# A change to a kernel

A Trainium2 kernel in raw Bass. Each change is traced through the code before it is run; then its result is given, and at the end why.

## The inputs

The reference program's inputs, by name, type and shape:

~~~text
x: float32 [2, 2048, 512]
ctx_1024: float32 [2, 77, 512]
L0_attn_W_in: float32 [1552, 512]
L0_attn_conv_w: float32 [1536, 4]
L0_attn_conv_b: float32 [1536]
L0_attn_A_param: float32 [16]
L0_attn_dt_bias: float32 [16]
L0_attn_W_out: float32 [512, 512]
L0_xattn_q_w: float32 [512, 512]
L0_xattn_q_b: float32 [512]
L0_xattn_k_w: float32 [512, 512]
L0_xattn_k_b: float32 [512]
L0_xattn_v_w: float32 [512, 512]
L0_xattn_v_b: float32 [512]
L0_xattn_o_w: float32 [512, 512]
L0_xattn_o_b: float32 [512]
L0_ffn_slot_query: float32 [1, 16, 512]
L0_ffn_d_Wq: float32 [512, 512]
L0_ffn_d_Wk: float32 [512, 512]
L0_ffn_d_Wv: float32 [512, 512]
L0_ffn_d_Wo: float32 [512, 512]
L0_ffn_d_bq: float32 [512]
L0_ffn_d_bk: float32 [512]
L0_ffn_d_bv: float32 [512]
L0_ffn_d_bo: float32 [512]
L0_ffn_c_Wq: float32 [512, 512]
L0_ffn_c_Wk: float32 [512, 512]
L0_ffn_c_Wv: float32 [512, 512]
L0_ffn_c_Wo: float32 [512, 512]
L0_ffn_c_bq: float32 [512]
L0_ffn_c_bk: float32 [512]
L0_ffn_c_bv: float32 [512]
L0_ffn_c_bo: float32 [512]
L0_ffn_e_ln_g: float32 [16, 512]
L0_ffn_e_ln_b: float32 [16, 512]
L0_ffn_e_W1: float32 [16, 512, 2048]
L0_ffn_e_b1: float32 [16, 2048]
L0_ffn_e_Wg: float32 [16, 512, 2048]
L0_ffn_e_bg: float32 [16, 2048]
L0_ffn_e_W2: float32 [16, 2048, 512]
L0_ffn_e_b2: float32 [16, 512]
~~~

## The kernel

This version passes the check below. Parts that the changes do not touch are left out, as marked.

~~~python
from contextlib import ExitStack
import concourse.bass as bass
import concourse.mybir as mybir
F32 = mybir.dt.float32
ALU = mybir.AluOpType
ACT = mybir.ActivationFunctionType
AX = mybir.AxisListType
P = 128
BATCH, SEQ, D = 2, 2048, 512
TOKENS = BATCH * SEQ
TILES = TOKENS // P
CHUNKS = SEQ // P
KC = D // P
HEADS = 16
HD = D // HEADS
HG = P // HD
GROUPS = HEADS // HG
# ... lines 18 to 21 left out
CTX = 77
SLOTS = 16
SROWS = HEADS * SLOTS
SM = SROWS // P
EXPERTS = 16
# ... lines 27 to 30 left out
UNIT = 4096
UNITS = 6
FQ = F // 4
def broadcast(ap, shape):
    return ap.broadcast_to(shape)
# ... lines 36 to 50 left out
        self.nc, self.tag, self.stack, self.arena, self.room, self.used, self.taken, self.lends = nc, tag, ExitStack(), arena, room, 0, [], lends
# ... lines 52 to 58 left out
    def sb(self, name, shape):
        size = 1
        for n in shape[1:]:
            size *= n
        if self.arena is not None and self.used + size <= self.room:
            flat = self.arena[0:shape[0], self.used:self.used + size]
            self.used += size
            return shaped(flat, shape)
        return self.stack.enter_context(self.nc.sbuf_tensor(f"{self.tag}_{name}", shape, F32))
    def banks(self, n=8):
        return [self.stack.enter_context(self.nc.psum_tensor(f"{self.tag}_bank{i}", [P, 512], F32)) for i in range(n)]
    def sem(self, name):
        self.taken.append(self.nc.alloc_semaphore(f"{self.tag}_{name}"))
        return self.taken[-1]
    def sems(self, *names):
        return {n: self.sem(n) for n in names}
    def pair(self, name):
        return [self.sem(f"{name}{i}") for i in range(2)]
# ... lines 77 to 82 stand in the diff
class Place:
    def __init__(self, space, at, end):
        self.space, self.at, self.end = space, at, end
    def sb(self, shape):
        size = 1
        for n in shape[1:]:
            size *= n
        flat = self.space[0:shape[0], self.at:self.at + size]
        self.at += size
        assert self.at <= self.end
        return shaped(flat, shape)
def shaped(flat, shape):
    names = "abcd"[:len(shape) - 1]
    dims = dict(zip(names, shape[1:]))
    return flat.rearrange(f"p ({' '.join(names)}) -> p {' '.join(names)}", **dims)
def wait_later(eng, sem, value):
    if not isinstance(value, int) or value > 0:
        eng.wait_ge(sem, value)
# ... lines 101 to 130 left out
        last = nc.scalar.activation(conv[:, m0 + i, :], bank[:, i * BT:(i + 1) * BT], ACT.Identity, bias=convb[:, m0 + i:m0 + i + 1], scale=taps[:, m0 + i, HALO:TAPS])
# ... lines 132 to 155 left out
        last = nc.gpsimd.tensor_tensor(conv, conv, product[:, k, :, :], ALU.add)
# ... lines 157 to 172 left out
def tables_stage(nc, io, hold):
    with Stage(nc, "tab", hold["arena"], PROJ0_AT, lends=True) as st:
# ... lines 175 to 189 left out
        norm = st.sb("norm", [P, HEADS, CHUNKS])
# ... lines 191 to 208 left out
        bank = [hold["score_banks"][:, i, :] for i in range(4)] + [b[:] for b in turns + proj]
# ... lines 210 to 224 left out
        with nc.Block() as block:
# ... lines 226 to 429 left out
            def _(dve):
# ... lines 431 to 443 left out
                for b in range(BATCH):
                    dve.wait_ge(s["v_ready"], b + 1)
                    nc.vector.tensor_tensor(vtok[:, b, :], bank[4 + b][0:CTX, :], vb[:], ALU.add).then_inc(s["vtok_ready"], 1)
# ... lines 447 to 468 left out
                nc.vector.tensor_tensor(norm[:], pos[:, 1, :, :], cume[:, 1, :, :], ALU.mult).then_inc(s["norm_steps"], 1)
                nc.vector.reciprocal(rate[:, 0, :, :].rearrange("p c (h g) -> p c g h", g=GROUPS), by_head(cume[:, 0, :, :])).then_inc(s["tables_done"], 1)
                dve.wait_ge(s["norm_steps"], 2)
                nc.vector.reciprocal(rnorm[:], norm[:]).then_inc(s["norm_steps"], 1)
# ... lines 473 to 487 left out
def norm_stats(nc, sem, x, stats):
    for i in range(len(x)):
        last = nc.vector.bn_stats(stats[:, i, 0:6], x[i])
    last.then_inc(sem, 1)
def norm_factors(nc, dve, sem, first, n, stats):
# ... lines 493 to 497 left out
        last = nc.vector.bn_aggr(stats[:, i, 6:8], stats[:, i, 0:6])
    last.then_inc(sem, 1)
    dve.wait_ge(sem, first + 2)
    nc.vector.tensor_tensor(var, var, stats[:, 0:n, 7:8], ALU.add).then_inc(sem, 1)
# ... lines 502 to 510 left out
        dve.wait_ge(sem, first + 7 + 3 * i)
        last = nc.vector.scalar_tensor_tensor(y, t, 1.5, y, ALU.add, ALU.mult)
        last.then_inc(sem, 1)
# ... lines 514 to 525 stand in the diff
    dve.wait_ge(sem, first + 3)
    nc.vector.tensor_scalar(y.bitcast(INT), var.bitcast(INT), 1, None, ALU.logical_shift_right).then_inc(sem, 1)
    dve.wait_ge(sem, first + 4)
# ... lines 529 to 534 left out
    dve.wait_ge(sem, first + COLUMN_STEPS)
    return nc.vector.tensor_scalar(stats[:, 0, 11:12], stats[:, 0, 6:7], y, -1.0, ALU.mult, ALU.mult)
def layernorm(nc, dve, sem, first, x, stats, out):
    norm_stats(nc, sem, x, stats)
    norm_factors(nc, dve, sem, first, len(x), stats)
    for i in range(len(x)):
        last = nc.vector.tensor_scalar(out[i], x[i], stats[:, i, 6:7], stats[:, i, 9:10], ALU.subtract, ALU.mult)
    return last
def mixer_parts(nc, io, hold, st):
# ... lines 544 to 549 left out
    yT = st.sb("yT", [P, BATCH, D])
    xr = [st.sb(f"xr{i}", [P, BATCH, D]) for i in range(2)]
    stats = [st.sb(f"stats{i}", [P, BATCH, 12]) for i in range(2)]
    x_in = [hold["z"][:, i, :, :] for i in range(2)]
    x1 = [st.sb("x1", [P, BATCH, D]), hold["x1_spare"]]
    bank, SC = hold["banks"], hold["score_banks"]
# ... lines 556 to 562 left out
    LAST = CHUNKS - 1
# ... lines 564 to 567 left out
    def load_rates(sp, c):
        wait_later(sp, s["yT_done"], 2 * (c - 1))
        for h in range(HG):
            sp.dma_start(rateT[c % 2][h * HD:(h + 1) * HD, :, :], broadcast(rate_v[c, h].unsqueeze(0), [HD, BATCH * GROUPS, P])).then_inc(rate_in[c % 2], 16)
    def load_residual(sp, c):
        wait_later(sp, s["res_done"], 2 * (c - 1))
# ... lines 574 to 596 left out
    def score(pe, c):
        at, conv = (c % 2) * P, hold["conv"][c // 2 % 2]
        wait_later(pe, s["res_done"], 2 * c)
# ... lines 600 to 650 left out
    def mask_scores(dve, c):
        dve.wait_ge(s["scores_done"], c + 1)
        for h in range(HG):
            nc.vector.tensor_tensor(scores[:, h, :, :], SCORE[h].rearrange("p (g l) -> p g l", g=GROUPS),
                                    broadcast(hold["tri"][:].unsqueeze(1), [P, GROUPS, P]), ALU.mult).then_inc(s["scores_masked"], 1)
# ... lines 656 to 662 left out
    def rate_outputs(dve, c):
        dve.wait_ge(s["y_done"], c + 1)
        dve.wait_ge(rate_in[c % 2], 16 * HG * (c // 2 + 1))
        wait_later(dve, s["out_done"], 2 * c)
        for b in range(BATCH):
            nc.vector.tensor_tensor(yT[:, b, :], Y[:], rateT[c % 2][:, b * GROUPS:(b + 1) * GROUPS, :].rearrange("p g t -> p (g t)"), ALU.mult).then_inc(s["yT_done"], 1)
    def residual(dve, c):
        u = c % 2
        dve.wait_ge(x_arrived[u], 16 * (c // 2 + 1))
        wait_later(dve, s["x1_done"], c - 1)
        for b in range(BATCH):
            dve.wait_ge(s["out_done"], 2 * c + b + 1)
            nc.vector.tensor_tensor(xr[u][:, b, :], outputs(c)[b], x_in[u][:, b, :], ALU.add).then_inc(s["res_done"], 1)
    def norm(dve, c):
        u = c % 2
        dve.wait_ge(s["res_done"], 2 * c + 2)
        wait_later(dve, s["x1_done"], c - 1)
        norm_stats(nc, s["ln_step"], [xr[u][:, b, :] for b in range(BATCH)], stats[u])
        norm_factors(nc, dve, s["ln_step"], LN_STEPS * c, BATCH, stats[u])
        nc.vector.scalar_tensor_tensor(stats[u][:, :, 11:12], stats[u][:, :, 6:7], -1.0, stats[u][:, :, 9:10], ALU.mult, ALU.mult).then_inc(s["stats_done"], 1)
    return dict(load_turned=load_turned, load_rates=load_rates, load_residual=load_residual, store=store, project=project, turn=turn, score=score,
                add_to_state=add_to_state, weigh_steps=weigh_steps, project_out=project_out, take_b=take_b, take=take, normalise=normalise,
                weigh_x=weigh_x, mask_scores=mask_scores, advance_state=advance_state, rate_outputs=rate_outputs, residual=residual, norm=norm,
                state=state, x1_stored=x1_stored, last_pair=LAST_PAIR)
# ... lines 687 to 691 left out
def fetch_half(sp, io, dst, arrived, e, unit, j):
    kind, half = unit // 2, unit % 2
    if kind < 2:
        src = (io["e_W1"], io["e_Wg"])[kind].rearrange("e (p k) f -> e p (k f)", p=P)[e, :, half * UNIT + j * HALF:half * UNIT + (j + 1) * HALF]
    else:
        src = io["e_W2"].rearrange("e (q p s) n -> e q p (s n)", q=4, p=P)[e, 2 * half + j, :, :]
    sp.dma_start(dst, src).then_inc(arrived, 16)
def fetch_unit(sp, io, dst, arrived, e, unit):
    kind, half = unit // 2, unit % 2
# ... lines 701 to 713 left out
        first = mixer_parts(nc, io, hold, mt)
# ... lines 715 to 718 left out
def cross_rows(nc, io, hold, ring, ring_in, st, first, slots, combine):
    wq, wo, qbias = hold["q_w"], hold["o_w"], hold["qbias"]
    space = hold["space"]
# ... lines 722 to 731 left out
    rden = c.sb([P, HEADS])
    d = Place(space, hold["rows_at"], hold["rows_at"] + 2048)
    yT = d.sb([P, KC, P])
    x1b = [d.sb([P, D]) for i in range(2)]
    xr = d.sb([P, D])
    d = Place(space, hold["tiles_at"], SPACE - 238 - GROUPS)
    x2T = [d.sb([P, KC, P]) for i in range(2)]
# ... lines 739 to 746 stand in the diff
    scores = SC[:, :, 0:HG * CTX].rearrange("p i (h s) -> p i h s", s=CTX)
    probs = pr[:].rearrange("p (i h) s -> p i h s", i=HG)
    s = st.sems("ob_in", "zeros", "mix_turned", "x1T_done", "q_done", "qT_done", "sc_done", "masked", "top_done", "shifted", "exp_done",
                "den_done", "rden_done", "normed", "pr_turned", "prT_done", "av_done", "yT_done", "o_done", "x1b_done",
                "res_done", "ln_step", "stats_done", "x2_done", "x2_turned", "x2T_done", "slot_sc", "slot_step", "slot_shift", "slot_alpha", "slot_exp", "slot_sum",
                "slot_turned", "sp_prT_done", "z_done", "z_added")
    x1_in, x2_stored, x2T_stored = st.pair("x1_in"), st.pair("x2_stored"), st.pair("x2T_stored")
    LAST = TILES - 1
    def load(sp, t, u):
        wait_later(sp, s["mix_turned"], t - 1)
        wait_later(sp, s["x1b_done"], t - 1)
        sp.dma_start(x1[u][:], io["x1"][bass.ds(t * P, P), :]).then_inc(x1_in[u], 16)
    def store_x2(sp, t, u):
        sp.wait_ge(s["x2_done"], t + 1 if not at_end(t) else TILES + 1)
        sp.dma_start(io["x2"][bass.ds(t * P, P), :], x2[u][:]).then_inc(x2_stored[u], 16)
    def store_x2T(sp, t, u):
        sp.wait_ge(s["x2T_done"], t + 1 if not at_end(t) else TILES + 1)
        sp.dma_start(io["x2T"][bass.ds(t * P, P), :], x2T[u][:].rearrange("p k t -> p (k t)")).then_inc(x2T_stored[u], 16)
# ... lines 765 to 782 left out
    def score(pe, t, b):
        pe.wait_ge(s["qT_done"], t + 1)
        if isinstance(t, int) and t == 0:
            pe.wait_ge(mix["scores_masked"], HG * CHUNKS)
        wait_later(pe, s["prT_done"], HG * t)
        for g in range(GROUPS):
            for h in range(HG):
                r = slice(h * HD, (h + 1) * HD)
# ... lines 791 to 797 stand in the diff
            last.then_inc(s["pr_turned"], 1)
    def weigh_values(pe, t, b):
        pe.wait_ge(s["qT_done"], min(t + 2, TILES) if isinstance(t, int) else t + 2)
        for g in range(GROUPS):
            pe.wait_ge(s["prT_done"], GROUPS * t + g + 1)
            for i in range(HG):
                h, r = g * HG + i, i * HD
                last = nc.tensor.matmul(AV[r:r + HD, g * P:(g + 1) * P], hold["v"][:, b, h * HD:(h + 1) * HD], prT[:, h, :],
                                        start=True, stop=True)
        last.then_inc(s["av_done"], 1)
    def project_out(pe, t):
        pe.wait_ge(s["yT_done"], t + 1)
        if isinstance(t, int) and t == 0:
            pe.wait_ge(mix["res_done"], BATCH * CHUNKS)
        if at_end(t):
            pe.wait_ge(s["x2T_done"], t - 1)
# ... lines 814 to 819 stand in the diff
    def at_end(t):
        return isinstance(t, int) and t == LAST
    def late(t):
        return isinstance(t, int) and t == LAST - 1
    def turned_bank(t):
        return SC[:, 2, :] if late(t) else TO[:]
    def slot_bank(t):
        return AV if at_end(t) else SLOT
    def alpha_of(t):
        return last_alpha if at_end(t) else alpha
    def turn_x2(pe, t, u):
        pe.wait_ge(s["x2_done"], t + 1)
# ... lines 832 to 837 left out
    def turn_last_x2(pe):
        pe.wait_ge(s["x2_done"], TILES + 1)
        pe.wait_ge(s["x2T_done"], LAST)
        for k in range(KC):
            last = nc.tensor.transpose(SC[:, 3 - k // 2, (k % 2) * P:(k % 2 + 1) * P], x2[1][:, k * P:(k + 1) * P], hold["ident"][:])
# ... lines 843 to 849 stand in the diff
                                        start=(k == 0), stop=(k == KC - 1))
        last.then_inc(s["slot_sc"], 1)
    def turn_slots(pe, t):
        pe.wait_ge(s["slot_exp"], t + 1)
# ... lines 854 to 857 left out
    def weigh_tokens(pe, t, u):
        pe.wait_ge(s["sp_prT_done"], t + 1)
        for m, to in enumerate((TOK, TO)):
            if m == 0:
                pe.wait_ge(s["x1T_done"], min(t + 4, TILES) if isinstance(t, int) else t + 4)
            else:
                pe.wait_ge(s["res_done"], min(t + 2, TILES) if isinstance(t, int) else t + 2)
# ... lines 865 to 874 left out
    def take_x2T(act, t, u, half):
        act.wait_ge(s["x2_turned"], t + 1)
        wait_later(act, s["slot_sc"], t - 1)
        wait_later(act, x2T_stored[u], 16 * half)
# ... lines 879 to 882 left out
    def slot_exponents(act, t):
# ... lines 884 to 892 left out
        last.then_inc(s["slot_exp"], 1)
    def take_probsT(act, t):
        wait_later(act, s["av_done"], t)
        for g in range(GROUPS):
            act.wait_ge(s["pr_turned"], GROUPS * t + g + 1)
            nc.scalar.activation(prT[:, g * HG:(g + 1) * HG, :].rearrange("p h t -> p (h t)"), SC[0:CTX, g, :], ACT.Copy).then_inc(s["prT_done"], 1)
    def scale_rows(act, t, u, half):
        act.wait_ge(s["stats_done"], t + 1)
        wait_later(act, x2_stored[u], 16 * half)
        wait_later(act, s["z_done"], 2 * t - 2)
        cols = slice(0, D) if not at_end(t) else slice(0, 2 * P)
        nc.scalar.activation(x2[u][:, cols], xr[:, cols], ACT.Identity, bias=stats[:, 0, 11:12], scale=stats[:, 0, 9:10]).then_inc(s["x2_done"], 1)
    LATE_HALF = slice(2 * P, 4 * P)
    def scale_last_half(dve):
        dve.wait_ge(s["stats_done"], TILES)
        dve.wait_ge(x2_stored[1], 16 * (TILES // 2 - 1))
        dve.wait_ge(s["z_done"], 2 * LAST - 2)
        nc.vector.tensor_scalar(x2[1][:, LATE_HALF], xr[:, LATE_HALF], stats[:, 0, 6:7], stats[:, 0, 9:10], ALU.subtract, ALU.mult).then_inc(s["x2_done"], 1)
    def take_last_x2T(dve):
        dve.wait_ge(s["x2_turned"], TILES)
        dve.wait_ge(s["slot_sc"], LAST - 1)
        dve.wait_ge(x2T_stored[1], 16 * (TILES // 2 - 1))
# ... lines 915 to 919 left out
    def take_yT(act, t):
        act.wait_ge(s["av_done"], t + 1)
        wait_later(act, s["o_done"], t)
        nc.scalar.activation(yT[:].rearrange("p k t -> p (k t)"), AV[:], ACT.Copy).then_inc(s["yT_done"], 1)
    def take_scores(dve, t, causal):
        src = scores
        dve.wait_ge(s["sc_done"], t + 1)
        wait_later(dve, s["pr_turned"], HG * t)
        if causal:
            nc.vector.tensor_tensor(probs, src, broadcast(hold["mask"][:].unsqueeze(1).unsqueeze(2), [P, HG, GROUPS, CTX]), ALU.add).then_inc(s["masked"], 1)
            src = probs
            dve.wait_ge(s["masked"], 1 if t == 0 else 2)
        nc.vector.tensor_reduce(top[:].rearrange("p (i h) -> p i h", i=HG), src, AX.X, ALU.max).then_inc(s["top_done"], 1)
# ... lines 933 to 940 left out
    def slot_maxima(dve, t, b):
        st_top = hold["top"][:, b, :]
        dve.wait_ge(s["slot_sc"], t + 1)
        wait_later(dve, s["slot_exp"], t)
        first = 3 * t
        nc.vector.tensor_reduce(tile_top[:], slot_bank(t)[:, 0:SROWS].rearrange("p (m t) -> p m t", m=SM), AX.X, ALU.max).then_inc(s["slot_step"], 1)
        dve.wait_ge(s["slot_step"], first + 1)
        nc.vector.scalar_tensor_tensor(tile_top[:], tile_top[:], SCALE, hold["kbias"][:], ALU.mult, ALU.add).then_inc(s["slot_step"], 1)
        dve.wait_ge(s["slot_step"], first + 2)
        nc.vector.tensor_tensor(new_top[:], st_top, tile_top[:], ALU.max).then_inc(s["slot_step"], 1)
        dve.wait_ge(s["slot_step"], first + 3)
        nc.vector.tensor_tensor(drop[:], st_top, new_top[:], ALU.subtract)
        nc.vector.tensor_tensor(shift[:], hold["kbias"][:], new_top[:], ALU.subtract).then_inc(s["slot_shift"], 1)
        dve.wait_ge(s["slot_shift"], t + 1)
        nc.vector.tensor_copy(st_top, new_top[:])
    def denominators(dve, t):
# ... lines 957 to 959 left out
        wait_later(dve, s["normed"], t)
        nc.vector.reciprocal(rden[:], den[:]).then_inc(s["rden_done"], 1)
    def slot_sums(dve, t, b):
        st_sum = hold["sum"][:, b, :]
        dve.wait_ge(s["slot_exp"], t + 1)
# ... lines 965 to 967 left out
    def add_token(dve, t, b, m):
        z = hold["z"][:, b, m, :]
        dve.wait_ge(s["z_done"], 2 * t + m + 1)
        nc.vector.scalar_tensor_tensor(z, z, alpha_of(t)[:, m:m + 1], (TOK, TO)[m][:], ALU.mult, ALU.add).then_inc(s["z_added"], 1)
# ... lines 972 to 976 left out
    def residual(dve, t, u):
        dve.wait_ge(s["o_done"], t + 1)
        dve.wait_ge(s["x1b_done"], t + 1)
        wait_later(dve, s["x2_done"], t)
        nc.vector.tensor_tensor(xr[:], TO[:], x1b[u][:], ALU.add).then_inc(s["res_done"], 1)
# ... lines 982 to 1005 stand in the diff
            for t in ts:
                body(t, t % 2, t // 2, lambda d, t=t: (t + d) // CHUNKS)
# ... lines 1008 to 1022 left out
    with nc.Block() as block:
        @block.sync
        def _(sp):
# ... lines 1026 to 1028 left out
            for c in range(CHUNKS):
# ... lines 1030 to 1041 left out
                if c == END - 1:
# ... lines 1043 to 1047 left out
                    sp.dma_start(ob[:], broadcast(io["o_b"].rearrange("(o n) -> o n", o=1), [P, D])).then_inc(s["ob_in"], 16)
            def step(t, u, half, seq):
# ... lines 1050 to 1056 left out
                if isinstance(t, int) and t == LAST - 1:
                    slots["fetch_extra"](sp, 0)
                    sp.wait_ge(s["q_done"], TILES)
                    sp.wait_ge(s["x1b_done"], TILES)
                    slots["fetch_extra"](sp, 1)
            tiles(sp, step)
            sp.wait_ge(s["av_done"], TILES)
            slots["fetch_rows"](sp)
            slots["fetch_extra"](sp, 2)
            sp.wait_ge(s["res_done"], TILES)
# ... lines 1067 to 1072 stand in the diff
        def _(pe):
            pe.wait_ge(mix["zeros"], 1)
            for c in range(END):
# ... lines 1076 to 1190 left out
        def _(dve):
# ... lines 1192 to 1222 left out
            def step(t, u, half, seq):
                if before(t, 2):
                    add_tokens(dve, t - 2, seq(-2))
                if ahead(t, 1) and before(t, 1):
                    take_queries(dve, t + 1)
                if isinstance(t, int) and t == 1:
                    first["norm"](dve, END)
                if isinstance(t, int) and t == LAST - 1:
                    slots["invert_sums"](dve, 0)
# ... lines 1232 to 1242 stand in the diff
                    take_scores(dve, t + 1, isinstance(t, int) and (t + 1) % CHUNKS == 0)
                if before(t, 1):
# ... lines 1245 to 1252 stand in the diff
                norm(dve, t)
            tiles(dve, step)
            slot_maxima(dve, LAST, 1)
            add_tokens(dve, LAST - 1, 1)
            slot_sums(dve, LAST, 1)
            dve.wait_ge(s["slot_sum"], 2 * TILES)
            slots["invert_sums"](dve, 1)
            dve.wait_ge(s["slot_alpha"], TILES)
            dve.wait_ge(s["z_added"], 2 * LAST)
            slots["divide_earlier"](dve, last_alpha)
            for m in range(SM):
# ... lines 1264 to 1269 stand in the diff
        def _(pool):
            nc.gpsimd.memset(first["state"][:], 0.0).then_inc(mix["zeros"], 1)
            for q in range(NP, MAIN + 1):
# ... lines 1273 to 1277 left out
            def step(t, u, half, seq):
# ... lines 1279 to 1281 left out
                if isinstance(t, int) and t == 0:
                    pool.wait_ge(mix["res_done"], BATCH * CHUNKS)
# ... lines 1284 to 1290 stand in the diff
                pool.wait_ge(x2_stored[u], 16 * TILES // 2)
                pool.wait_ge(x2T_stored[u], 16 * TILES // 2)
            slots["clear"](pool)
            combine["shift"](pool)
def expert_parts(nc, io, hold, ring, ring_in, st):
    dwv, dwo, space = hold["dwv"], hold["dwo"], hold["space"]
    d = Place(space, D_AT, hold["rows_at"])
    znT = d.sb([P, KC, BATCH, SROWS])
    extra = [[space[:, at + j * HALF:at + (j + 1) * HALF] for j in range(2)] for at in (A_AT, B_AT, C_AT)]
# ... lines 1300 to 1303 left out
    aoT = d.sb([P, GROUPS, BATCH, SLOTS])
# ... lines 1305 to 1309 left out
    d = Place(space, hold["rows_at"], SPACE - 238 - GROUPS)
    pick = d.sb([P, EXPERTS, ROWS])
# ... lines 1312 to 1322 stand in the diff
    dbv, cbk, cbv, cbq = (d.sb([P, GROUPS]) for i in range(4))
    rsum = d.sb([P, BATCH, SM])
    keep = d.sb([P, SM])
    stats = d.sb([P, 16])
    rows = shaped(up[:], [P, 4, P])
    slot, dbo, ln_g, ln_b = (rows[:, i, :] for i in range(4))
# ... lines 1329 to 1338 left out
    TO, AV, TOK, SLOT = hold["banks"]
    bank = hold["all_banks"] = [hold["score_banks"][:, i, :] for i in range(4)] + [AV, SLOT, TOK, TO]
    AO, WO = bank[5], bank[1]
    slot_w_in = hold["slot_w_in"]
    s = st.sems("dbv_in", "rows_in", "small_w_in", "kv_w_in", "cwq_in", "cwo_in", "zeros", "consts", "rsum_done", "zn_done", "shares_done",
                "znT_done", "znT_last", "slots_pe", "aoT_act", "rows_dve", "o_step", "ln_step", "hm_done", "up_done", "silu_done", "gu_done",
# ... lines 1345 to 1348 left out
    Y4_DONE, OT_DONE, V4_OUT, KBD_DONE, VBD_DONE = 1, 2, 3, 4, 5
    K4_OUT, M2_OUT, KB_OUT = 1, 1 + KC, 2 + KC
# ... lines 1351 to 1356 stand in the diff
    def slot_of(unit, e):
        return ring_turn(UNITS * e + unit) % UNITS if isinstance(e, int) else (unit + UNITS - EXTRA) % UNITS
    def uses(unit, e):
        if isinstance(e, int):
            return ring_turn(UNITS * e + unit) // UNITS
        return e - 1 if unit < EXTRA else e
    def unit_of(pe, e, unit):
        i = extra_of(unit, e)
        if i is not None:
# ... lines 1366 to 1371 stand in the diff
            last.then_inc(unit_used[slot_of(unit, e)], 1)
    def wait_done(eng, e):
        if not isinstance(e, int) or e > 0:
            eng.wait_ge(unit_used[slot_of(UNITS - 1, e - 1)], uses(UNITS - 1, e - 1) + 1)
    def expert(pe, e, u, half):
        first = isinstance(e, int) and e == 0
# ... lines 1378 to 1407 left out
        for half in range(2):
            weights = unit_of(pe, e, 4 + half)
            if final and half == 1:
                for i in range(4):
                    down(weights, 2, i)
                for part in range(2):
                    pe.wait_ge(last_in[part], 16)
# ... lines 1415 to 1421 left out
    def masked(dve, e, u):
        wait_later(dve, s["up_done"], 2 * e - 2)
        nc.vector.tensor_tensor(hm[u][:], hT[:], broadcast(pick[:, bass.ds(e, 1), :], [P, KC, ROWS]), ALU.mult)
        nc.vector.tensor_tensor(pm[u][:], quarter[:], broadcast(pick[:, bass.ds(e, 1), :], [P, 4, ROWS]), ALU.mult).then_inc(s["hm_done"], 1)
# ... lines 1426 to 1437 left out
    def experts(eng, body):
        for e in range(EXTRA_AT[-1] // UNITS + 1):
            body(e, e % 2, e // 2)
        with eng.Fori(EXTRA_AT[-1] // UNITS // 2 + 1, EXPERTS // 2 - 1) as i:
# ... lines 1442 to 1444 left out
            body(e, e % 2, e // 2)
    def fetch_extra(sp, unit):
# ... lines 1447 to 1452 stand in the diff
        sp.dma_start(b2, io["slot_rows"][:, 4, :]).then_inc(s["rows_in"], 16)
    def fetch_biases(sp):
        for w, src in ((0, io["e_b1"]), (1, io["e_bg"])):
            sp.dma_start(bias[0:4 * EXPERTS, w, :], src.rearrange("e (q f) -> (e q) f", q=4)).then_inc(s["rows_in"], 16)
    def stream(sp):
# ... lines 1458 to 1466 left out
        def step(e, u, half):
            for unit in range(UNITS):
                if isinstance(e, int) and (extra_of(unit, e) is not None or ring_turn(UNITS * e + unit) < UNITS):
                    continue
                slot = slot_of(unit, e)
                sp.wait_ge(unit_used[slot], uses(unit, e))
                if isinstance(e, int) and e == EXPERTS - 1 and unit == UNITS - 1:
                    fetch_half(sp, io, ring[:, slot, 0:HALF], ring_in[slot], e, unit, 0)
                    src = io["e_W2"].rearrange("e (q p s) n -> e q p (s n)", q=4, p=P)[e, 3, :, :]
# ... lines 1476 to 1484 stand in the diff
            sp.dma_start(dst[:], src.rearrange(layout, p=P)).then_inc(sem, 16)
        combine_weights(cwk, io["c_Wk"], "(p k) n -> p k n", s["kv_w_in"])
        combine_weights(cwv, io["c_Wv"], "(p k) n -> p k n", s["kv_w_in"])
        combine_weights(cwqT, io["c_WqT"], "(k p) n -> p k n", s["cwq_in"])
        sp.wait_ge(unit_used[slot_of(0, EXPERTS - 1)], uses(0, EXPERTS - 1) + 1)
# ... lines 1490 to 1493 left out
    def wait_ring(sp):
        sp.wait_ge(unit_used[slot_of(1, EXPERTS - 1)], uses(1, EXPERTS - 1) + 1)
    def spread_bias(pool):
        pool.wait_ge(s["dbv_in"], 16)
        nc.gpsimd.tensor_copy(dbvb[:], broadcast(dbv[:].unsqueeze(2), [P, GROUPS, ROWS])).then_inc(s["zeros"], 1)
    def constants(pool):
        nc.gpsimd.memset(pick[:], 0.0).then_inc(s["zeros"], 1)
# ... lines 1501 to 1505 left out
        nc.gpsimd.affine_select(out=q4, in_=q4, compare_op=ALU.not_equal, fill=1.0, base=0,
                                pattern=[[-1, 4], [0, BATCH], [-4, SLOTS]], channel_multiplier=1).then_inc(s["consts"], 1)
        p4 = pick[:].rearrange("p e (b r) -> p e b r", b=BATCH)
        nc.gpsimd.affine_select(out=p4, in_=p4, compare_op=ALU.not_equal, fill=1.0, base=0,
                                pattern=[[1, EXPERTS], [0, BATCH], [-1, SLOTS]], channel_multiplier=0).then_inc(s["consts"], 1)
# ... lines 1511 to 1517 left out
    def clear(pool):
        pool.wait_ge(s["small_w_in"], 4 * 16)
        nc.gpsimd.tensor_copy(cbqb[:], broadcast(cbq[:].unsqueeze(2), [P, GROUPS, P])).then_inc(s["zeros"], 1)
# ... lines 1521 to 1534 left out
        half = HG * SLOTS
# ... lines 1536 to 1553 left out
    def multiply(pe):
# ... lines 1555 to 1562 left out
        for i in range(2):
            keep_busy(pe, 4)
            pe.wait_ge(s["ln_step"], (2, 4)[i])
            if i == 0:
                pe.wait_ge(s["consts"], 10)
            nc.tensor.matmul(bank[7][:, i:i + 1], even[:].rearrange("p q r -> p (q r)"), stats[:, (6, 9)[i]:(7, 10)[i]], start=True, stop=True).then_inc(s["slots_pe"], 1)
# ... lines 1569 to 1607 left out
        half = HG * SLOTS
# ... lines 1609 to 1659 left out
    def normalise(dve):
        INT = mybir.dt.int32
        mean, var, off, spread, half, y, t, middle = (stats[:, i:i + 1] for i in (6, 7, 8, 9, 10, 11, 12, 13))
        dve.wait_ge(s["rows_in"], 4 * 16)
        nc.vector.tensor_tensor(slot, slot, dbo, ALU.add).then_inc(s["o_step"], 1)
# ... lines 1665 to 1673 left out
        nc.vector.tensor_tensor(o[:], WO[:, 0:P], slot, ALU.add).then_inc(s["ln_step"], 1)
        dve.wait_ge(s["ln_step"], 1)
        nc.vector.bn_stats(stats[:, 0:6], o[:]).then_inc(s["o_step"], 1)
        dve.wait_ge(s["o_step"], 2)
        nc.vector.bn_aggr(stats[:, 6:8], stats[:, 0:6]).then_inc(s["ln_step"], 1)
        dve.wait_ge(s["slots_pe"], AVERAGED + 1)
        nc.vector.tensor_tensor(off, mean, bank[7][:, 0:1], ALU.subtract).then_inc(s["ln_step"], 1)
        nc.vector.tensor_copy(middle, bank[7][:, 0:1]).then_inc(s["o_step"], 1)
        dve.wait_ge(s["ln_step"], 3)
        nc.vector.scalar_tensor_tensor(spread, off, off, var, ALU.mult, ALU.add).then_inc(s["ln_step"], 1)
# ... lines 1684 to 1687 left out
        nc.vector.tensor_scalar(t, bank[7][:, 1:2], EPS, None, ALU.add).then_inc(s["ln_step"], 1)
        dve.wait_ge(s["ln_step"], 5)
        nc.vector.tensor_scalar(y.bitcast(INT), t.bitcast(INT), 1, None, ALU.logical_shift_right).then_inc(s["ln_step"], 1)
        dve.wait_ge(s["ln_step"], 6)
        nc.vector.tensor_scalar(y.bitcast(INT), y.bitcast(INT), -1.0, float(MAGIC), ALU.mult, ALU.add).then_inc(s["ln_step"], 1)
        for i in range(3):
            dve.wait_ge(s["ln_step"], 7 + 2 * i)
            nc.vector.tensor_scalar(t, y, y, half, ALU.mult, ALU.mult).then_inc(s["ln_step"], 1)
            dve.wait_ge(s["ln_step"], 8 + 2 * i)
            nc.vector.tensor_scalar(y, t, 1.5, y, ALU.add, ALU.mult).then_inc(s["ln_step"], 1)
        dve.wait_ge(s["ln_step"], 13)
# ... lines 1699 to 1703 left out
        nc.vector.tensor_tensor(hm[0][:], turned.rearrange("p (k r) -> p k r", k=KC), broadcast(pick[:, 0:1, :], [P, KC, ROWS]), ALU.mult).then_inc(s["hm_done"], 1)
# ... lines 1705 to 1720 left out
        for src, dst, bias_, ready in ((bank[4], kbd, cbk, K_DONE), (bank[5], vbd, cbv, V_DONE)):
            dve.wait_ge(s["tail_pe"], ready)
            for hh in range(HG):
                r = slice(hh * HD, (hh + 1) * HD)
                last = nc.vector.tensor_tensor(dst[r, :, :, hh, :], src[r, 0:GROUPS * ROWS].rearrange("p (g b q) -> p g b q", g=GROUPS, b=BATCH),
                                               broadcast(bias_[r, :].unsqueeze(2).unsqueeze(3), [HD, GROUPS, BATCH, SLOTS]), ALU.add)
            last.then_inc(s["tail_dve"], 1)
    def take_values(dve, b):
        for i in range(b * SM, (b + 1) * SM):
# ... lines 1730 to 1736 stand in the diff
                tail_act=s["tail_act"], tail_dve=s["tail_dve"], vo_out=s["vo_out"], counts=(M2_OUT, KB_OUT, VBD_DONE))
T2 = 2
def fetch_turned(sp, io, hold, i, u):
    sp.dma_start(hold["x2T"][u][:].rearrange("p t k n -> p t (k n)"),
                 io["x2T"].rearrange("(t p) n -> p t n", p=P)[:, bass.ds(i * T2, T2), :]).then_inc(hold["x2T_in"][u], 16)
# ... lines 1742 to 1748 stand in the diff
    sc = [room.sb([P, T2, SROWS]) for i in range(2)]
    pr = [room.sb([P, T2, SROWS]) for i in range(2)]
    top = [room.sb([P, T2 * HEADS]) for i in range(2)]
    den = room.sb([P, T2 * HEADS])
    rden = [room.sb([P, T2 * HEADS]) for i in range(2)]
    prT = [room.sb([P, T2, SM, P]) for i in range(2)]
    xr = [room.sb([P, T2, D]) for i in range(2)]
    stats = [room.sb([P, T2, 12]) for i in range(2)]
    out = [room.sb([P, T2, D]) for i in range(2)]
    bank = hold["all_banks"]
    SCORES, TURNED, OUT = (bank[4], bank[5]), (bank[2], bank[3]), ((bank[7], bank[6]), (bank[0], bank[1]))
    s = st.sems("sc_done", "sc_out", "top_done", "shifted", "exp_done", "den_done", "rden_done", "normed", "pr_turned", "prT_done",
# ... lines 1761 to 1763 left out
    LAST = STEPS - 1
# ... lines 1765 to 1769 left out
    def load_tokens(sp, i, u):
        wait_later(sp, s["res_done"], i - 1)
# ... lines 1772 to 1783 left out
    def turn(pe, i, u):
        pe.wait_ge(s["normed"], i + 1)
# ... lines 1786 to 1791 left out
    def at_end(i):
        return isinstance(i, int) and i >= LAST - 1
    def add_tokens(pe, i, u):
        pe.wait_ge(s["last_tokens"], 2 * 16)
        pe.wait_ge(s["res_done"], i - 1)
# ... lines 1797 to 1800 left out
    def project_out(pe, i, u, b):
# ... lines 1802 to 1804 left out
        wait_later(pe, s["res_done"], i - 1)
        for j in range(T2):
            for m in range(SM):
                last = nc.tensor.matmul(OUT[u][j][:], prT[u][:, j, m, :], hold["vo"][:, b, m, :], start=(m == 0 and not at_end(i)), stop=(m == SM - 1))
            last.then_inc(s["o_done"], 1)
    def take_scores(dve, i, u, b):
# ... lines 1811 to 1816 left out
        nc.vector.tensor_reduce(top[u][:], sc[u][:].rearrange("p t (h q) -> p (t h) q", q=SLOTS), AX.X, ALU.max).then_inc(s["top_done"], 1)
    def denominators(dve, i, u):
        dve.wait_ge(s["exp_done"], i + 1)
        nc.vector.tensor_reduce(den[:], pr[u][:].rearrange("p t (h q) -> p (t h) q", q=SLOTS), AX.X, ALU.add).then_inc(s["den_done"], 1)
        dve.wait_ge(s["den_done"], i + 1)
        wait_later(dve, s["normed"], i - 1)
        nc.vector.reciprocal(rden[u][:], den[:]).then_inc(s["rden_done"], 1)
    def residual(dve, i, u, half):
        wait_later(dve, s["out_done"], i - 1)
        if at_end(i):
            for j in range(T2):
                dve.wait_ge(s["o_done"], T2 * i + j + 1)
                last = nc.vector.bn_stats(stats[u][:, j, 0:6], sums(i, u, j))
            last.then_inc(s["ln_step"], 1)
            return
        dve.wait_ge(x2_in[u], 16 * (half + 1))
        for j in range(T2):
            dve.wait_ge(s["o_done"], T2 * i + j + 1)
            last = nc.vector.tensor_tensor(xr[u][:, j, :], OUT[u][j][:], x2[u][:, j, :], ALU.add)
        last.then_inc(s["res_done"], 1)
        dve.wait_ge(s["res_done"], i + 1)
        norm_stats(nc, s["ln_step"], [xr[u][:, j, :] for j in range(T2)], stats[u])
    def factors(dve, i, u):
        norm_factors(nc, dve, s["ln_step"], LN_STEPS * i, T2, stats[u])
        nc.vector.scalar_tensor_tensor(stats[u][:, :, 11:12], stats[u][:, :, 6:7], -1.0, stats[u][:, :, 9:10], ALU.mult, ALU.mult).then_inc(s["stats_done"], 1)
# ... lines 1842 to 1971 left out
    return dict(feed=feed, start=start, multiply=multiply, activate=activate, normalise=normalise_all, shift=shift)
def decoder_layer(nc, io):
    with Stage(nc, "all") as keep:
        ring = keep.sb("ring", [P, UNITS, UNIT])
        ring_in = [nc.alloc_semaphore(f"ring_in{i}") for i in range(UNITS)]
        hold = dict(
# ... lines 1978 to 1986 left out
            space=keep.sb("space", [P, SPACE]),
            slot_w_in=nc.alloc_semaphore("slot_w_in"),
        )
        space = hold["space"]
# ... lines 1991 to 2039 left out
def kernel(**inputs):
# ... lines 2041 to 2050 left out
    slot = np.asarray(inputs["L0_ffn_slot_query"]).reshape(SLOTS, D)
# ... lines 2052 to 2061 left out
    io = {name: nc.dram_tensor(f"in_{name}", a.shape, F32, kind="ExternalInput").ap() for name, a in arrays.items()}
# ... lines 2063 to 2070 left out
~~~

## The check

Each version is built for the chip and then run in the instruction-level simulator with its race detector on. The run must end, and the outputs must be finite and agree with the reference within bounds. A version can fail by a data race, a semaphore race, a deadlock, NaN or inf, wrong values, a read of memory that it has not written, or a refusal by the build. The simulator fills memory that was never written with NaN and refuses most reads of bytes that still belong to an earlier tile.

## Change 1, to the kernel above

~~~diff
--- before.py
+++ after.py
@@ -77,6 +77,7 @@
 ROWS = BATCH * SLOTS
 EXTRA_AT = (3, 7, 10, 14, 18)
 EXTRA = len(EXTRA_AT)
+HALF_AT = 8
 HALF = UNIT // 2
 A_AT, B_AT, C_AT, D_AT = 0, UNIT, 2 * UNIT, 3 * UNIT
 SPACE = 3 * UNIT + 9664
@@ -514,12 +515,14 @@
     dve.wait_ge(sem, first + LN_STEPS)
 COLUMN_STEPS = 11
 def norm_column(nc, dve, sem, first, x, stats):
+    nc.vector.bn_stats(stats[:, 0, 0:6], x).then_inc(sem, 1)
+    return column_factors(nc, dve, sem, first, stats[:, 0, 0:6], stats)
+def column_factors(nc, dve, sem, first, parts, stats):
     var, y, t, half = stats[:, 0, 8:9], stats[:, 0, 9:10], stats[:, 0, 10:11], stats[:, 0, 12:13]
     INT = mybir.dt.int32
-    nc.vector.bn_stats(stats[:, 0, 0:6], x).then_inc(sem, 1)
     dve.wait_ge(sem, first + 1)
     nc.vector.memset(var, EPS)
-    nc.vector.bn_aggr(stats[:, 0, 6:8], stats[:, 0, 0:6]).then_inc(sem, 1)
+    nc.vector.bn_aggr(stats[:, 0, 6:8], parts).then_inc(sem, 1)
     dve.wait_ge(sem, first + 2)
     nc.vector.tensor_scalar(var, var, stats[:, 0, 7:8], None, ALU.add)
     nc.vector.tensor_scalar(half, stats[:, 0, 7:8], EPS, -0.5, ALU.add, ALU.mult).then_inc(sem, 1)
@@ -739,8 +742,9 @@
     x2 = [d.sb([P, D]) for i in range(2)]
     sp_pr = d.sb([P, SM, P])
     sp_prT = d.sb([P, SROWS])
-    d = Place(space, SPACE - 100, SPACE)
-    stats = d.sb([P, 1, 13])
+    d = Place(space, SPACE - 106, SPACE)
+    both = d.sb([P, 1, 19])
+    stats, last_stats = both[:, :, 6:19], both[:, 0, 0:12]
     tile_top, new_top, drop, shift, alpha, last_alpha, tile_sum = (d.sb([P, SM]) for i in range(7))
     SC, (TO, AV, TOK, SLOT) = hold["score_banks"], hold["banks"]
     mix = hold["mix"]
@@ -791,7 +795,7 @@
                 last = nc.tensor.matmul(SC[:, h, g * CTX:(g + 1) * CTX], qT[r, g, :], hold["k"][r, b, g, :], start=True, stop=True)
         last.then_inc(s["sc_done"], 1)
     def turn_probs(pe, t):
-        pe.wait_ge(s["normed"], t + 1 if not at_end(t) else TILES + 1)
+        pe.wait_ge(s["normed"], t + 1)
         for g in range(GROUPS):
             for h in range(HG):
                 last = nc.tensor.transpose(SC[0:CTX, g, h * P:(h + 1) * P], pr[:, h * GROUPS + g, :], hold["ident"][:])
@@ -814,6 +818,12 @@
             pe.wait_ge(s["z_added"], 2 * (t - 1))
         else:
             wait_later(pe, s["x2T_done"], t)
+        if at_end(t):
+            for j, bank in enumerate((TO, AV)):
+                for k in range(KC):
+                    last = nc.tensor.matmul(bank[:, 0:2 * P], yT[:, k, :], wo[:, k, 2 * j * P:2 * (j + 1) * P], start=(k == 0), stop=(k == KC - 1))
+                last.then_inc(s["o_done"], 1)
+            return
         for k in range(KC):
             last = nc.tensor.matmul(TO[:], yT[:, k, :], wo[:, k, :], start=(k == 0), stop=(k == KC - 1))
         last.then_inc(s["o_done"], 1)
@@ -843,7 +853,8 @@
         last.then_inc(s["x2_turned"], 1)
     def slot_scores(pe, t, u):
         pe.wait_ge(s["x2T_done"], t + 1 if not at_end(t) else TILES + 1)
-        wait_later(pe, s["slot_exp"], t)
+        if not at_end(t):
+            wait_later(pe, s["slot_exp"], t)
         for m in range(SM):
             for k in range(KC):
                 last = nc.tensor.matmul(slot_bank(t)[:, m * P:(m + 1) * P], hold["m1"][:, k, m * P:(m + 1) * P], x2T[u][:, k, :],
@@ -982,24 +993,24 @@
     def norm(dve, t):
         dve.wait_ge(s["res_done"], t + 1)
         norm_column(nc, dve, s["ln_step"], COLUMN_STEPS * t, xr[:], stats).then_inc(s["stats_done"], 1)
+    def norm_last(dve, u):
+        first = COLUMN_STEPS * LAST
+        dve.wait_ge(s["x1b_done"], TILES)
+        dve.wait_ge(s["x2_done"], LAST)
+        dve.wait_ge(s["ln_step"], first)
+        for j, (bank, done) in enumerate(((TO, s["ln_step"]), (AV, s["res_done"]))):
+            cols = slice(2 * j * P, 2 * (j + 1) * P)
+            dve.wait_ge(s["o_done"], TILES + j)
+            nc.vector.tensor_tensor(xr[:, cols], bank[:, 0:2 * P], x1b[u][:, cols], ALU.add).then_inc(done, 1)
+            dve.wait_ge(done, first + 1 if j == 0 else TILES)
+            nc.vector.bn_stats(last_stats[:, 6 * j:6 * j + 6], xr[:, cols]).then_inc(s["ln_step"], 1)
+        column_factors(nc, dve, s["ln_step"], first + 2, last_stats[:], stats).then_inc(s["stats_done"], 1)
     def add_bias(pool, t, u, half):
         pool.wait_ge(x1_in[u], 16 * (half + 1))
         wait_later(pool, s["res_done"], t - 1)
         nc.gpsimd.tensor_tensor(x1b[u][:], x1[u][:], ob[:], ALU.add).then_inc(s["x1b_done"], 1)
-    def group_half(half):
-        g = slice(2 * half, 2 * half + 2)
-        part = probs[:, :, g, :]
-        return part, broadcast(rden[:].rearrange("p (i h) -> p i h", i=HG)[:, :, g].unsqueeze(3), [P, HG, 2, CTX])
-    def normalise_half(dve):
-        dve.wait_ge(s["rden_done"], TILES)
-        part, factors = group_half(1)
-        nc.vector.tensor_tensor(part, part, factors, ALU.mult).then_inc(s["normed"], 1)
     def normalise(pool, t):
         pool.wait_ge(s["rden_done"], t + 1)
-        if at_end(t):
-            part, factors = group_half(0)
-            nc.gpsimd.tensor_tensor(part, part, factors, ALU.mult).then_inc(s["normed"], 1)
-            return
         nc.gpsimd.tensor_tensor(pr[:], pr[:], broadcast(rden[:].unsqueeze(2), [P, HEADS, CTX]), ALU.mult).then_inc(s["normed"], 1)
     def tiles(eng, body):
         def alone(*ts):
@@ -1067,6 +1078,10 @@
             slots["fetch_biases"](sp)
             store_x2(sp, LAST, 1)
             store_x2T(sp, LAST, 1)
+            sp.wait_ge(s["slot_sc"], TILES)
+            for u in range(2):
+                sp.wait_ge(x2T_stored[u], 16 * TILES // 2)
+            slots["fetch_half_unit"](sp)
             slots["stream"](sp)
             combine["feed"](sp, slots)
         @block.tensor
@@ -1232,11 +1247,10 @@
                     for m in range(SM):
                         slots["divide_tokens"](dve, 0, m)
                 if at_end(t):
-                    residual(dve, t, u)
-                    norm(dve, t)
+                    norm_last(dve, u)
                     scale_last_half(dve)
+                    slot_maxima(dve, t - 1, seq(-1))
                     take_last_x2T(dve)
-                    slot_maxima(dve, t - 1, seq(-1))
                     slot_sums(dve, t - 1, seq(-1))
                     return
                 if ahead(t, 1):
@@ -1245,8 +1259,6 @@
                     slot_maxima(dve, t - 1, seq(-1))
                 if ahead(t, 1):
                     denominators(dve, t + 1)
-                if isinstance(t, int) and t == LAST - 1:
-                    normalise_half(dve)
                 if before(t, 1):
                     slot_sums(dve, t - 1, seq(-1))
                 residual(dve, t, u)
@@ -1264,6 +1276,8 @@
                 dve.wait_ge(s["z_done"], 2 * LAST + m + 1)
                 slots["add_last"](dve, m, (TOK, TO)[m][:])
             slots["take_last_tokens"](dve)
+            for u in range(2):
+                dve.wait_ge(x2_stored[u], 16 * TILES // 2)
             slots["normalise"](dve)
             combine["normalise"](dve, slots)
         @block.gpsimd
@@ -1284,7 +1298,7 @@
                     nc.gpsimd.memset(hold["z"][:], 0.0).then_inc(s["zeros"], 1)
             tiles(pool, step)
             slots["spread_bias"](pool)
-            pool.wait_ge(s["o_done"], TILES)
+            pool.wait_ge(s["o_done"], TILES + 1)
             slots["constants"](pool)
             pool.wait_ge(s["z_done"], 2 * TILES)
             for u in range(2):
@@ -1312,11 +1326,12 @@
     bias = d.sb([P, 2, FQ])
     hm = [d.sb([P, KC, ROWS]) for i in range(2)]
     pm = [d.sb([P, 4, ROWS]) for i in range(2)]
+    half_unit = d.sb([P, HALF])
     gu = d.sb([P, FQ])
     guT = d.sb([P, 4, P])
-    cbo = d.sb([P, D])
     cbqb = d.sb([P, GROUPS, P])
-    hold["kb2"] = d.sb([P, BATCH, GROUPS, HG * SLOTS])
+    cbo = space[:, C_AT - D:C_AT]
+    hold["kb2"] = shaped(pick[:].rearrange("p e r -> p (e r)"), [P, BATCH, GROUPS, HG * SLOTS])
     d = Place(space, SPACE - 238, SPACE - 100)
     even = d.sb([P, 4, ROWS])
     d = Place(space, SPACE - 72, SPACE)
@@ -1351,6 +1366,7 @@
     unit_used = [st.sem(f"unit_used{i}") for i in range(UNITS)]
     last_in = st.pair("last_in")
     extra_in = [st.sem(f"extra_in{i}") for i in range(EXTRA)]
+    half_in = st.sem("half_in")
     def extra_of(unit, e):
         n = UNITS * e + unit if isinstance(e, int) else None
         return EXTRA_AT.index(n) if n in EXTRA_AT else None
@@ -1366,6 +1382,9 @@
             pe.wait_ge(extra_in[i], 16 if i < 3 else 2 * 16)
             return extra[i]
         pe.wait_ge(ring_in[slot_of(unit, e)], 16 * (uses(unit, e) + 1))
+        if isinstance(e, int) and UNITS * e + unit == HALF_AT:
+            pe.wait_ge(half_in, 16)
+            return [half_unit, ring[:, slot_of(unit, e), HALF:]]
         return [ring[:, slot_of(unit, e), j * HALF:(j + 1) * HALF] for j in range(2)]
     def release(last, e, unit):
         if extra_of(unit, e) is None:
@@ -1447,6 +1466,8 @@
         fetch_unit(sp, io, space[:, (A_AT, B_AT, C_AT)[unit]:(A_AT, B_AT, C_AT)[unit] + UNIT], extra_in[unit], EXTRA_AT[unit] // UNITS, EXTRA_AT[unit] % UNITS)
     def fetch_extra_half(sp, i, j):
         fetch_half(sp, io, extra[i][j], extra_in[i], EXTRA_AT[i] // UNITS, EXTRA_AT[i] % UNITS, j)
+    def fetch_half_unit(sp):
+        fetch_half(sp, io, half_unit[:], half_in, HALF_AT // UNITS, HALF_AT % UNITS, 0)
     def fetch_rows(sp):
         sp.dma_start(dbv[:], io["d_bv"]).then_inc(s["dbv_in"], 16)
         sp.dma_start(rows, io["slot_rows"][:, 0:4, :]).then_inc(s["rows_in"], 16)
@@ -1476,9 +1497,12 @@
                     for part in range(2):
                         at = part * HALF // 2
                         sp.dma_start(ring[:, slot, HALF + at:HALF + at + HALF // 2], src[:, at:at + HALF // 2]).then_inc(last_in[part], 16)
+                elif isinstance(e, int) and UNITS * e + unit == HALF_AT:
+                    fetch_half(sp, io, ring[:, slot, HALF:], ring_in[slot], e, unit, 1)
                 else:
                     fetch_unit(sp, io, ring[:, slot, :], ring_in[slot], e, unit)
-            if isinstance(e, int) and e == 1:
+            if isinstance(e, int) and e == 3:
+                wait_done(sp, 2)
                 sp.dma_start(cbo[:], broadcast(io["c_bo"].rearrange("(o n) -> o n", o=1), [P, D])).then_inc(s["small_w_in"], 16)
         experts(sp, step)
         def combine_weights(dst, src, layout, sem):
@@ -1730,7 +1754,7 @@
             dve.wait_ge(s["tail_pe"], VO_DONE + i + 1)
             nc.vector.scalar_tensor_tensor(hold["vo"][:, b, i % SM, :], cbo[:], 1.0 / HEADS, bank[VO_BANKS[i]][:],
                                            ALU.mult, ALU.add).then_inc(s["vo_out"], 1)
-    return dict(wait_ring=wait_ring, fetch_extra=fetch_extra, fetch_rows=fetch_rows, fetch_biases=fetch_biases, stream=stream, spread_bias=spread_bias, constants=constants,
+    return dict(fetch_half_unit=fetch_half_unit, wait_ring=wait_ring, fetch_extra=fetch_extra, fetch_rows=fetch_rows, fetch_biases=fetch_biases, stream=stream, spread_bias=spread_bias, constants=constants,
                 clear=clear, turn_tokens=turn_tokens, output_bias=output_bias, multiply=multiply, value_outputs=value_outputs,
                 take_tokens=take_tokens, activate=activate_all, invert_sums=invert_sums, divide_tokens=divide_tokens, divide_earlier=divide_earlier,
                 add_last=add_last, take_last_tokens=take_last_tokens, normalise=normalise, take_values=take_values, keep_busy=keep_busy,
@@ -1742,7 +1766,7 @@
 def fetch_tokens(sp, io, hold, i, u):
     sp.dma_start(hold["x2"][u][:], io["x2"].rearrange("(t p) n -> p t n", p=P)[:, bass.ds(i * T2, T2), :]).then_inc(hold["x2_in"][u], 16)
 def combine_parts(nc, io, hold, st):
-    room = Place(hold["space"], A_AT, C_AT)
+    room = Place(hold["space"], A_AT, C_AT - D)
     STEPS = TILES // T2
     PER_SEQ = STEPS // BATCH
     x2T, x2, x2T_in, x2_in = hold["x2T"], hold["x2"], hold["x2T_in"], hold["x2_in"]
~~~

### Trace

1. The diff in order.
- `HALF_AT = 8` is added.
- `norm_column` is split; `column_factors` takes `parts`.
- Cross `stats` becomes columns 6:19 of `both`, and `last_stats` columns 0:12, placed at `SPACE - 106`.
- `turn_probs` waits for `normed` t+1.
- The last `project_out` writes two 256-column halves, to TO and AV.
- The last `slot_scores` drops its `slot_exp` wait.
- `norm_last` is added; `normalise_half` and the half split in pool go.
- SP gains waits and `fetch_half_unit`.
- DVE's last step is reordered and waits for `x2_stored` before `normalise`; pool waits `o_done` TILES+1.
- `half_unit` is added, `cbo` moves to `C_AT - D`, `kb2` aliases `pick`.
- `half_in` is added, with a special case in `unit_of` and one in `stream`; the `cbo` load moves to e == 3.
- The combine room ends at `C_AT - D`.

2. `ln_step` in an ordinary tile: `bn_stats` increments once, then `column_factors` waits first+1. That is the old sequence, with `memset` after the wait as before. For the last tile, LAST = 31 and first = 11*31 = 341. The add of half 0 makes 342, and the wait is 342. Its `bn_stats` makes 343. Half 1's add goes to `res_done` (32), waited as TILES. Its `bn_stats` makes 344. `column_factors` gets first 343 and waits 344. The counts agree, and every increment comes from DVE.

3. Do the statistics overlap? Parts are `both` 0:12, `bn_aggr` writes stats 6:8, which is `both` 12:14, and `var` is column 14. They are disjoint. Two six-value groups of 256 values each have equal weight. ScalarE's read of tile 30's columns is closed by `dve.wait_ge(s["x2_done"], LAST)`, since tile 30's scaling makes `x2_done` 31. The same wait frees `xr`.

4. Space of the small Place: 19 + 7*2 = 33, from SPACE-106 to SPACE-73. The old one ran SPACE-100 to SPACE-73. Expert `even` takes 4*32 = 128 from SPACE-238 to SPACE-110, and `dbv` starts at SPACE-72. Neither is touched.

5. PSUM of the last projection. Does PE overwrite AV while ScalarE reads it? `take_yT(31)` reads AV and raises `yT_done` to 32, for which `project_out` waits first. TO: the `x2T_done` and `z_added` waits remain. DVE reads TO after `o_done` 32, while PE writes AV, another bank. It reads AV after 33. The Trainium skill's PSUM page makes a collision a matter of bank and quadrant, so TO against AV is free. Each group starts with start=True in its own bank, so no bits of another open group are cleared.

6. Who overwrites TO and AV next? `weigh_tokens` on TO for tiles 30 and 31 waits `res_done` 32, raised after both adds. Tile 31's slot scores go to AV and wait `x2T_done` 33, which follows x2, which follows the statistics, hence DVE's AV read. The dropped `slot_exp` wait protected SLOT; the last tile uses AV. Closed.

7. DVE's new order: `norm_last`, `scale_last_half`, `slot_maxima(30)`, `take_last_x2T`. `slot_maxima(30)` needs `slot_sc` 31, whose input is x2T of tile 30, not tile 31's second half. `slot_exp` 30 comes from tile 29. No cycle appears in printed lines; PE's order is left out. ScalarE's exponents for 30 need the earlier maxima.

8. `normed`: pool now increments once per tile, 32 in all, and `turn_probs` waits t+1. `denominators` waits `normed` t. The DVE half, with its `rden_done` wait, has no remaining consumer. Closed.

9. `o_done` totals 33. Pool's `constants` clears `pick`, which starts at `rows_at`, the place of `yT`. Both projection halves read `yT`, and the wait is 33. `fetch_biases` lands on `bias`, at rows_at+512 to +1536, both `x1b` buffers; SP waited `res_done` 32, raised by the second add, and the first add was waited before it.

10. Expert Place in floats: pick 512, bias 1024, hm 256, pm 256, half_unit 2048, gu 512, guT 512, cbqb 512 = 5632, where it was 4608. The end is 21952-242 = 21710, so `rows_at` may be at most 16078. `rows_at` is in left-out lines, so the total cannot be decided.

11. What lies under `half_unit`, rows_at+2048 to +4096? Suspicion: if `tiles_at` were rows_at+2048, it would cover both x2T and x2, and SP waits only for `slot_sc` 32 and `x2T_stored`, not `z_done` or `x2_stored`. `tiles_at` is not printed. With a tile block flush at the end, `tiles_at` = 21710-2560 = 19150, x2T ends at 20174, and with `rows_at` 16078 `half_unit` ends at 20174 too. Then `gu` and `guT` fall on x2, which is just what DVE's new `x2_stored` waits guard. The printed waits fit that layout; the other stays an unproved risk. The 1024 floats before x2T have an owner that is not printed.

12. In that layout, x2's readers include PE's token sums, closed by DVE's `z_done` waits, and the stores, closed by 16*16 = 256 on each `x2_stored`. DVE's `gu` writes come behind `normalise`, `hm_done` and PE.

13. Unit 8 is e = 1, unit 2. Taking `ring_turn` as n less the extras before it (3, 7), it gives 6: slot 0, use 1. It is not below UNITS, so `stream` does reach the new branch. SP loads j = 1 into the upper half with one increment of 16; PE waits ring_in 32 and `half_in` 16, and returns half 0 from `half_unit`. `fetch_half` for kind 1 reads Wg columns 0:2048 and 2048:4096. The slot is released once as usual. Later counts of slot 0 are unchanged.

14. `cbo` at 7680 to 8192 is the end of extra 1, unit 7, used by expert 1. At e == 3, `wait_done(sp, 2)` waits for expert 1's last unit: n = 11, turn 8, slot 2, use 1, value 2. That orders the overwrite. Where extras 3 and 4 lie is left out. If pool's `small_w_in` 64 counts `cbo`, it merely waits longer; no printed expert line waits for `clear`.

15. Combine room: 1024+1024+64+32+64+1024+2048+48+2048 = 7376, limit 7680. In bytes that is 29504 of 30720. It fits and does not meet `cbo`.

16. `kb2` on `pick`: both are 512 floats. The last read of `pick` is `masked` for expert 15, and the key block follows the tail, which depends on the experts' output. The dependency chain orders it. Whether hidden lines of `clear` touch `kb2` is not shown.

17. Weighing: all printed counts close. The riskiest new access is the DMA into `half_unit`; for x2T it is closed by `sp.wait_ge(s["slot_sc"], TILES)` and the `x2T_stored` waits. A race over x2 or the unprinted gap is the main possible failure, then a refusal for space. The forecast is a pass.

Verdict before the run: it passes the check (chance of passing: 72 in 100).

### Result

The version passed the check.

## Why change 1 passed

A near version failed with a data race:

~~~text
RaceCondition: Single-core race (core 0)
WRITE(all_space) without proper synchronization with prior op READ(all_space) which is PE instruction #4181, but this WRITE is only synchronized with PE instructions through #4180.
Prior Instruction I-4787 :  PE Matmult out=[dt.float32@mxw_bank1_set:[[512, 128], [1, 256]]] in=[dt.float32@all_space_set+12544:[[21952, 128], [1, 256]], dt.float32@all_space_set+16053:[[21952, 128], [1, 128]]] start_tensor_calc=True stop_tensor_calc=False tile_size=(128, 128) tile_position=(0, 0) 
Current Instruction I-11231 :  PL Memset wait:S[crs_o_done]>=32 out=[dt.float32@all_space_set+16053:[[21952, 128], [1, 512]]] mode=Const constant=0  update:S[exp_zeros]++1
~~~

From that version to this one:

~~~diff
--- before.py
+++ after.py
@@ -743,7 +743,7 @@
     sp_pr = d.sb([P, SM, P])
     sp_prT = d.sb([P, SROWS])
-    d = Place(space, SPACE - 100, SPACE)
-    stats = d.sb([P, 1, 13])
-    last_stats = d.sb([P, 12])
+    d = Place(space, SPACE - 106, SPACE)
+    both = d.sb([P, 1, 19])
+    stats, last_stats = both[:, :, 6:19], both[:, 0, 0:12]
     tile_top, new_top, drop, shift, alpha, last_alpha, tile_sum = (d.sb([P, SM]) for i in range(7))
     SC, (TO, AV, TOK, SLOT) = hold["score_banks"], hold["banks"]
@@ -1299,5 +1299,5 @@
             tiles(pool, step)
             slots["spread_bias"](pool)
-            pool.wait_ge(s["o_done"], TILES)
+            pool.wait_ge(s["o_done"], TILES + 1)
             slots["constants"](pool)
             pool.wait_ge(s["z_done"], 2 * TILES)
~~~

The last projection now raises `o_done` twice, after each `last.then_inc(s["o_done"], 1)` of the loop over `(TO, AV)`, so its total is 33. Both halves read `yT`, and `pick` of the experts starts at the same place, `rows_at`. Pool's `nc.gpsimd.memset(pick[:], 0.0)` may therefore start only after the second half. `pool.wait_ge(s["o_done"], TILES + 1)` orders that.

The near version waited `TILES`, shown as `wait:S[crs_o_done]>=32`. Value 32 comes with the last TO matmul, likely PE #4180. PE #4181 is I-4787: it writes 256 columns of `mxw_bank1`, likely AV, and reads 128 columns from `all_space_set+16053`. The Pool memset I-11231 writes 512 columns from that address. The pair is named by the message, and the counts come from the code: 32 covers one half and 33 both. The hunk that changes the wait removes this race. In the kernel before the change, one group raised `o_done` to 32 after all reads of `yT`, so the wait on `TILES` protected them.

On a chip. No chip run of this version is shown, and a pass in the simulator leaves that open.

The trace in hindsight. Step 9 decided it: `pick` "starts at `rows_at`, the place of `yT`", both halves read it, "and the wait is 33". 

Steps 10 and 11 rested on the unprinted `rows_at` and `tiles_at`, step 11 on an assumed layout. The message puts `rows_at` at 16053, so the Place ends at 16053 + 5632 = 21685, within 21710, and `half_unit` covers 18101 to 20149. Steps 7, 12, 14 and 16 also leaned on left-out lines for PE's order, the `gu` writes, the later extras and the readers of `pick`.

The pass settles, for the simulator, the doubts over x2, the gap before x2T and space. Step 17 called the DMA into `half_unit` riskiest, while the race shown by the near run was on `pick`.

To carry over. When one accumulation group is split into two that each raise the same semaphore, find every wait on its old total and check whether memory still read by the second group is reused behind it.
